# A change to a kernel

A Trainium2 kernel in Tile for eight cores. Each change is traced through the code before it is run; then its result is given, and at the end why.

## The inputs

From the reference program:

~~~python
kernel_name = 'mk_xattn_seq_d2_seqx_r4_8c29da'
~~~

The reference program's inputs, by name, type and shape, before any split over the cores:

~~~text
x: bfloat16 [2, 512, 320]
ctx_768: bfloat16 [2, 1024, 192]
L0_xattn_w_q: bfloat16 [320, 320]
L0_xattn_w_k: bfloat16 [192, 320]
L0_xattn_w_v: bfloat16 [192, 320]
L0_xattn_w_k_dis: bfloat16 [192, 320]
L0_xattn_w_v_dis: bfloat16 [192, 320]
L0_xattn_w_out: bfloat16 [320, 320]
L0_xattn_b_out: bfloat16 [320]
L1_xattn_Wq: bfloat16 [320, 320]
L1_xattn_Wk: bfloat16 [192, 320]
L1_xattn_Wv: bfloat16 [192, 320]
L1_xattn_Wo: bfloat16 [320, 320]
L1_xattn_bo: bfloat16 [320]
~~~

## The kernel

This version passes the check below.

~~~python
import contextlib
import concourse.bass as bass
from concourse import mybir
from concourse.kernels.custom_comms.operand import get_peer_info
from concourse.libnrt import PhysicalAddress, logical_to_physical_core_id
BF = mybir.dt.bfloat16
F32 = mybir.dt.float32
ALU = mybir.AluOpType
ACT = mybir.ActivationFunctionType
ET = mybir.EngineType
PS = bass.MemoryType.PSUM
EC = [(0, 112), (112, 112), (224, 96)]
SHIFT = 48.0
LOW, HIGH = 1e-33, 1e29
def input_shard_spec():
    return {
        "x": ("core_a", ("core_b", "hbm"), None),
        "ctx_768": ("core_a", None, None),
    }
def kernel(tc, ins, outs):
    nc = tc.nc
    out = outs[0]
    x, ctx = ins["x"], ins["ctx_768"]
    ctx0 = ctx[0, :, :]
    with (
        tc.tile_pool(name="const", bufs=1) as cp,
        tc.tile_pool(name="work", bufs=1) as wp,
        tc.tile_pool(name="pt", bufs=15) as ptp,
        tc.manual_schedule(),
        contextlib.ExitStack() as stack,
        contextlib.ExitStack() as kv_done,
    ):
        x_sb = cp.tile([128, 320], BF, name="x_sb")
        tok = cp.tile([128, 192], BF, name="tok")
        wq0 = cp.tile([112, 3, 320], BF, name="wq0")
        wkd = cp.tile([96, 2, 320], BF, name="wkd")
        wk0 = cp.tile([96, 2, 320], BF, name="wk0")
        wvd = cp.tile([96, 2, 320], BF, name="wvd")
        wv0 = cp.tile([96, 2, 320], BF, name="wv0")
        wout = cp.tile([80, 4, 320], BF, name="wout")
        ctx_sb = cp.tile([128, 2, 192], BF, name="ctx_sb")
        wk1 = cp.tile([96, 2, 384], BF, name="wk1")
        wq1 = cp.tile([112, 3, 384], BF, name="wq1")
        wv1 = cp.tile([96, 2, 320], BF, name="wv1")
        wo = cp.tile([128, 3, 320], BF, name="wo")
        b0 = cp.tile([128, 320], BF, name="b0")
        sel1 = cp.tile([128, 128], BF, name="sel1")
        sel0 = cp.tile([128, 128], BF, name="sel0")
        k_sl = [cp.tile([128, 3, 256], BF, name=f"k{d}") for d in range(4)]
        v_sl = [cp.tile([128, 2, 20, 17], BF, name=f"v{d}") for d in range(4)]
        every = cp.tile([128, 8, 320], BF, name="every")
        kbd = cp.tile([120, 3, 4, 48], BF, name="kbd")
        vbd = cp.tile([80, 4, 2, 48], BF, name="vbd")
        def rows(eng, t, w):
            eng.dma_start(out=t[:, 0:2, 0:320], in_=w[0:224, :].rearrange("(c p) e -> p c e", p=112))
            eng.dma_start(out=t[0:96, 2, 0:320], in_=w[224:320, :])
        def dcs(eng, t, w):
            eng.dma_start(out=t[:, :, 0:320], in_=w[:, :].rearrange("(c p) e -> p c e", p=96))
        zero = cp.tile([128, 512], BF, name="zero")
        ones = cp.tile([128, 512], BF, name="ones")
        ot = cp.tile([128, 3, 128], BF, name="ot")
        eps = cp.tile([128, 512], BF, name="eps")
        tot = cp.tile([128, 4], BF, name="tot")
        ident = cp.tile([128, 128], BF, name="ident")
        nc.vector.memset(zero[:], 0.0)
        nc.vector.memset(tok[64:128, :], 0.0)
        nc.vector.memset(tok[32:64, :], 0.0)
        nc.vector.memset(b0[:], 0.0)
        nc.scalar.preload_act_table_set("natural_log_exp_and_others")
        quarter = nc.scalar.partition_id() % 4
        nc.sync.dma_start(out=x_sb[:], in_=x[0, :, :])
        nc.gpsimd.dma_start(out=tok[0:32, :], in_=ctx0[0:32, :])
        nc.gpsimd.dma_start(out=tok[32:48, :], in_=ctx0[1008:1024, :])
        nc.gpsimd.memset(ident[:], 1.0)
        nc.gpsimd.affine_select(out=ident[:], in_=ident[:], compare_op=ALU.is_equal, fill=0.0, base=0,
                                pattern=[[-1, 128]], channel_multiplier=1)
        rows(nc.sync, wq0, ins["L0_xattn_w_q"])
        dcs(nc.sync, wkd, ins["L0_xattn_w_k_dis"])
        dcs(nc.sync, wk0, ins["L0_xattn_w_k"])
        dcs(nc.sync, wvd, ins["L0_xattn_w_v_dis"])
        dcs(nc.sync, wv0, ins["L0_xattn_w_v"])
        nc.sync.dma_start(out=wout[:], in_=ins["L0_xattn_w_out"][:, :].rearrange("(c p) e -> p c e", p=80))
        nc.vector.memset(ones[:], 1.0)
        mq = cp.tile([128, 8], F32, name="mq")
        nc.gpsimd.memset(mq[:], 1.0)
        nc.gpsimd.affine_select(out=mq[:], in_=mq[:], compare_op=ALU.is_ge, fill=0.0, base=0,
                                pattern=[[-16, 8]], channel_multiplier=1)
        nc.gpsimd.affine_select(out=mq[:], in_=mq[:], compare_op=ALU.is_ge, fill=0.0, base=15,
                                pattern=[[16, 8]], channel_multiplier=-1)
        mqp = cp.tile([128, 2], F32, name="mqp")
        m3 = cp.tile([120, 3], F32, name="m3")
        nc.gpsimd.memset(m3[:], 1.0)
        nc.gpsimd.affine_select(out=m3[:], in_=m3[:], compare_op=ALU.is_ge, fill=0.0, base=0,
                                pattern=[[-40, 3]], channel_multiplier=1)
        nc.gpsimd.affine_select(out=m3[:], in_=m3[:], compare_op=ALU.is_ge, fill=0.0, base=39,
                                pattern=[[40, 3]], channel_multiplier=-1)
        b16 = cp.tile([96, 6], BF, name="b16")
        nc.gpsimd.memset(b16[:], 2.0)
        nc.gpsimd.memset(b16[:, 2:3], 1.0)
        nc.gpsimd.memset(b16[:, 5:6], 1.0)
        nc.gpsimd.affine_select(out=b16[:], in_=b16[:], compare_op=ALU.is_ge, fill=0.0, base=0,
                                pattern=[[-16, 6]], channel_multiplier=1)
        nc.gpsimd.affine_select(out=b16[:], in_=b16[:], compare_op=ALU.is_ge, fill=0.0, base=15,
                                pattern=[[16, 6]], channel_multiplier=-1)
        nc.vector.memset(vbd[:, 2:4, :, :], 0.0)
        nc.vector.memset(ot[64:128, 0, :], 0.0)
        nc.vector.memset(ctx_sb[:, 0, 0:1], 0.0)
        nc.vector.memset(wo[64:128, 0, :], 0.0)
        nc.gpsimd.memset(eps[:].bitcast(F32), 0.0)
        nc.gpsimd.memset(eps[0:1, 0:340].rearrange("p (h d) -> p h d", d=17)[:, :, 16:17], 1e-36)
        nc.vector.memset(sel0[:], 0.0)
        nc.vector.memset(sel0[0:1, :], 1.0)
        nc.gpsimd.affine_select(out=sel1[:], in_=ones[:, 0:128], compare_op=ALU.is_equal, fill=0.0, base=-1,
                                pattern=[[0, 128]], channel_multiplier=1)
        nc.vector.memset(kbd[:, 0, 3, :], 0.0)
        nc.vector.memset(kbd[:, 1, 0, :], 0.0)
        nc.vector.memset(wk1[:, :, 320:384], 0.0)
        nc.vector.memset(wq1[:, :, 320:384], 0.0)
        nc.vector.memset(v_sl[0][:, :, :, 16:17], 1.0)
        nc.scalar.dma_start(out=ctx_sb[:], in_=ctx0[bass.ds(quarter * 256, 256), :].rearrange("(p b) c -> p b c", b=2))
        nc.sync.dma_start(out=b0[0:1, :], in_=ins["L0_xattn_b_out"][:].unsqueeze(0))
        nc.sync.dma_start(out=b0[1:2, :], in_=ins["L1_xattn_bo"][:].unsqueeze(0))
        dcs(nc.sync, wk1, ins["L1_xattn_Wk"])
        rows(nc.sync, wq1, ins["L1_xattn_Wq"])
        dcs(nc.sync, wv1, ins["L1_xattn_Wv"])
        def open_exchange():
            nonlocal kv
            nc.gpsimd.memset(every[:].rearrange("p r e -> p (r e)").bitcast(F32), 0.0)
            kv = kv_done.enter_context(tc.collective(
                replica_groups=[list(range(8))], sems=8,
                shared_outs=[t[:] for d in (1, 2, 3) for t in (k_sl[d], v_sl[d])] + [every[:]]))
            w1o = ins["L1_xattn_Wo"]
            nc.sync.dma_start(out=wo[0:64, 0, :], in_=w1o[0:64, :])
            for c, p0, p1 in ((1, 0, 64), (1, 64, 128), (2, 0, 64), (2, 64, 96), (2, 96, 128)):
                nc.sync.dma_start(out=wo[p0:p1, c, :], in_=w1o[128 * c - 64 + p0:128 * c - 64 + p1, :])
        kv = None
        xt = wp.tile([112, 3, 128], BF, name="xt")
        tokT = wp.tile([96, 2, 3, 16], BF, name="tokT")
        qt = wp.tile([120, 3, 128], BF, name="qt")
        e0t = wp.tile([96, 4, 128], BF, name="e0t")
        r0 = wp.tile([128, 4, 6], BF, name="r0")
        r16 = wp.tile([128, 4, 6, 16], BF, name="r16")
        p0 = wp.tile([96, 4, 128], BF, name="p0")
        vw = wp.tile([96, 4, 320], BF, name="vw")
        ctxT = wp.tile([96, 2, 256], BF, name="ctxT")
        x1t = wp.tile([112, 3, 128], BF, name="x1t")
        qp = wp.tile([128, 3, 2, 2, 64], BF, name="qp")
        def q1_mm(ps, m, qs=slice(0, 128)):
            for j in (0, 2, 1):
                n = EC[j][1]
                nc.tensor.matmul(ps, lhsT=wq1[0:n, j, m * 128:(m + 1) * 128], rhs=x1t[0:n, j, qs],
                                 start=j == 0, stop=j == 1)
        psX = stack.enter_context(tc.tile_pool(name="psX", bufs=2, space=PS))
        def mbank(shape, dt=F32):
            return psX.tile(shape, dt, name="m", tag="m")
        with tc.tile_pool(name="psF", bufs=2, space=PS) as psF, tc.tile_pool(name="psG", bufs=4, space=PS) as psG:
            def fbank(shape, dt=F32):
                return psF.tile(shape, dt, name="f", tag="f")
            def bank(shape, dt=F32):
                return psG.tile(shape, dt, name="g", tag="g")
            junk = mbank([128, 512])
            def warm(n, cols=512):
                for _ in range(n):
                    nc.tensor.matmul(junk[:, 0:cols], lhsT=zero[:, 0:128], rhs=zero[:, 0:cols], start=True, stop=True)
            warm(4)
            warm(1, 48)
            for j, (e0, n) in enumerate(EC):
                xps = bank([112, 128], BF)
                nc.tensor.transpose(xps[0:n, :], x_sb[:, e0:e0 + n], ident[:])
                (nc.vector.tensor_copy if j == 1 else nc.scalar.copy)(xt[0:n, j, :], xps[0:n, :])
            nc.vector.reduce_sum(mqp[:], mq[:].rearrange("p (a k) -> p k a", k=2), axis=mybir.AxisListType.X)
            open_exchange()
            warm(3, 128)
            HC = [(0, 120), (120, 120), (240, 80)]
            qps = [fbank([120, 2, 128]), fbank([80, 1, 128])]
            def q0_mm(j, ms):
                n = EC[j][1]
                for m in ms:
                    c0, w = HC[m]
                    nc.tensor.matmul(qps[m // 2][:, m % 2, :], lhsT=wq0[0:n, j, c0:c0 + w], rhs=xt[0:n, j, :],
                                     start=j == 0 and m != 1, stop=j == 2 and m != 0, skip_group_check=True)
            q0_mm(0, (0, 1))
            tps = bank([96, 2, 128], BF)
            for c in range(2):
                nc.tensor.transpose(tps[:, c, :], tok[:, c * 96:(c + 1) * 96], ident[:])
            nc.vector.tensor_copy(tokT[:], tps[:, :, 0:48].rearrange("p c (s t) -> p c s t", t=16))
            q0_mm(1, (0, 1))
            q0_mm(2, (0, 1))
            nc.scalar.copy(qt[:, 0:2, :], qps[0][:])
            DIS, ANAT = slice(0, 3, 2), slice(1, 2)
            def tok_mm(ps, w, c0, n, ts):
                for c in range(2):
                    nc.tensor.matmul(ps[:, ts, :], lhsT=w[:, c, c0:c0 + n], rhs=tokT[:, c, ts, :],
                                     start=c == 0, stop=c == 1)
            def spread(out, ps, n):
                rs = slice(0, 40 * n)
                k = out.shape[1]
                nc.vector.tensor_tensor(out, ps.rearrange("p m s t -> p m (s t)").unsqueeze(2).broadcast_to([40 * n, k, n, 48]),
                                        m3[rs, 0:n].unsqueeze(1).unsqueeze(3).broadcast_to([40 * n, k, n, 48]), op=ALU.mult)
            kps = [bank([w, 1, 3, 16]) for _, w in HC]
            def k0_chunk(m):
                c0, w = HC[m]
                tok_mm(kps[m][:, 0], wkd, c0, w, slice(0, 3))
                tok_mm(kps[m][:, 0], wk0, c0, w, ANAT)
                h0 = int(m == 1)
                spread(kbd[0:w, m:m + 1, h0:h0 + w // 40, :], kps[m][:], w // 40)
            k0_chunk(0)
            k0_chunk(1)
            for j in range(3):
                q0_mm(j, (2,))
            nc.scalar.copy(qt[0:80, 2, :], qps[1][:, 0, :])
            k0_chunk(2)
            del kps
            del qps
            PAIRS = [[(0, 0)], [(0, 2), (1, 0)], [(1, 2)], [(2, 0)]]
            def s0_mm(out, m, swap=False):
                for i, (c, b) in enumerate(PAIRS[m]):
                    w = HC[c][1]
                    k, q = kbd[0:w, c, b:b + 2, :].rearrange("p h t -> p (h t)"), qt[0:w, c, :]
                    if swap:
                        k, q = q, k
                    nc.tensor.matmul(out, lhsT=k, rhs=q, start=i == 0, stop=i == len(PAIRS[m]) - 1)
            def s0_half(hf):
                s = fbank([96, 2, 128])
                for i in range(2):
                    s0_mm(s[:, i, :], 2 * hf + i)
                nc.scalar.activation(e0t[:, 2 * hf:2 * hf + 2, :], s[:], ACT.Exp, scale=float(40 ** -0.5))
            def l_half(hf):
                for i in range(2 * hf, 2 * hf + 2):
                    nc.tensor.matmul(lps[hf][:, i - 2 * hf, :], lhsT=e0t[:, i, :], rhs=b16[:], start=True, stop=True)
            def recip(hf):
                ms = slice(2 * hf, 2 * hf + 2)
                with nc.allow_low_precision("bf16 softmax normaliser"):
                    nc.vector.reciprocal(r0[:, ms, :], lps.pop(hf)[:])
            def r_half(hf):
                ms = slice(2 * hf, 2 * hf + 2)
                nc.vector.tensor_copy(r16[:, ms, :, :], r0[:, ms, :].unsqueeze(3).broadcast_to([128, 2, 6, 16]))
            def v0_mm(ps, w, ms, ts):
                for i, m in enumerate(ms):
                    tok_mm(ps[:, i], w, m * 80, 80, ts)
            vps = [bank([80, 2, 3, 16]) for _ in range(2)]
            def v0_half(hf):
                ms = (2 * hf, 2 * hf + 1)
                v0_mm(vps[hf], wvd, ms, DIS)
                v0_mm(vps[hf], wv0, ms, ANAT)
            v0_half(0)
            s0_half(0)
            s0_half(1)
            spread(vbd[:, 0:2, :, :], vps[0][:], 2)
            v0_half(1)
            lps = {0: bank([128, 2, 6])}
            cps = [mbank([96, 2, 128], BF) for _ in range(2)]
            def ctx_copy(c):
                nc.scalar.copy(ctxT[:, c, :], cps.pop(0)[:].rearrange("p b k -> p (b k)"))
            for c in range(2):
                for b in range(2):
                    nc.tensor.transpose(cps[c][:, b, :], ctx_sb[:, b, c * 96:(c + 1) * 96], ident[:])
            ctx_copy(0)
            def k1_chunks(ms, bank=bank):
                ps = bank([128, len(ms), 256])
                for i, m in enumerate(ms):
                    for c in range(2):
                        nc.tensor.matmul(ps[:, i, :], lhsT=wk1[:, c, m * 128:(m + 1) * 128], rhs=ctxT[:, c, :],
                                         start=c == 0, stop=c == 1)
                return lambda: nc.scalar.copy(k_sl[0][:, ms[0]:ms[0] + len(ms), :], ps[:])
            def vw_block(m):
                ps = bank([96, 320])
                nc.tensor.matmul(ps[:], lhsT=vbd[:, m, :, :], rhs=wout[:, m, :], start=True, stop=True)
                nc.scalar.copy(vw[:, m, :], ps[:])
            def x1_mm(lhs, rhs, first=False, last=False, js=(0, 2, 1)):
                for j in js:
                    e0, n = EC[j]
                    nc.tensor.matmul(x1ps[j][0:n, :], lhsT=lhs(e0, n), rhs=rhs, start=first, stop=last,
                                     skip_group_check=True)
            def rb_half(hf, rb):
                for i in range(2):
                    nc.tensor.matmul(rb[:, i, :], lhsT=r16[:, 2 * hf + i, :, :], rhs=ident[:], start=True, stop=True)
                for i in range(2):
                    nc.vector.tensor_tensor(p0[:, 2 * hf + i, :], e0t[:, 2 * hf + i, :], rb[:, i, :], op=ALU.mult)
            l_half(0)
            vw_block(0)
            recip(0)
            spread(vbd[:, 2:4, :, :], vps[1][:], 2)
            r_half(0)
            del vps
            lps[1] = fbank([128, 2, 6])
            l_half(1)
            vw_block(1)
            recip(1)
            r_half(1)
            vw_block(2)
            vw_block(3)
            ctx_copy(1)
            x1ps = [fbank([112, 128]) for _ in range(2)]
            def x1_start(js):
                x1_mm(lambda e0, n: x_sb[:, e0:e0 + n], ident[:], first=True, js=js)
                x1_mm(lambda e0, n: b0[:, e0:e0 + n], sel0[:], js=js)
            x1_start((0,))
            rb_half(0, bank([96, 2, 128]))
            rb_half(1, mbank([96, 2, 128]))
            x1_start((1,))
            x1ps.append(bank([112, 128]))
            x1_start((2,))
            for m in range(4):
                x1_mm(lambda e0, n: vw[:, m, e0:e0 + n], p0[:, m, :], last=m == 3)
            for h in range(2):
                qs = slice(64 * h, 64 * h + 64)
                nc.vector.tensor_copy(x1t[:, 0, qs], x1ps[0][:, qs])
                nc.scalar.copy(x1t[0:96, 2, qs], x1ps[2][0:96, qs])
                nc.vector.tensor_copy(x1t[:, 1, qs], x1ps[1][:, qs])
            k1_chunks((0,))()
            k1_chunks((1,))()
            def q_out(ps, m, hs):
                n = hs.stop - hs.start
                nc.vector.tensor_tensor(
                    qp[:, m, hs, :, :].rearrange("p h a q -> p a h q"),
                    ps.rearrange("p (h q) -> p h q", h=n).unsqueeze(1).broadcast_to([128, 2, n, 64]),
                    mqp[:].unsqueeze(2).unsqueeze(3).broadcast_to([128, 2, n, 64]), op=ALU.mult)
            q1 = [mbank([128, 64]) for _ in range(2)]
            q1_mm(q1[0][:], 0, slice(0, 64))
            k1_chunks((2,))()
            q1_mm(q1[1][:], 0, slice(64, 128))
            q_out(q1[0][:], 0, slice(0, 1))
            q_out(q1[1][:], 0, slice(1, 2))
            q1.clear()
            def q_chunk(m):
                q1.append(mbank([128, 128]))
                q1_mm(q1[0][:], m)
            def q_copy(m):
                q_out(q1.pop()[:], m, slice(0, 2))
        def pa_of(arm, r):
            root = arm.logical - arm.logical % 8
            return PhysicalAddress.from_phys(
                logical_to_physical_core_id(root + r, arm.node_id_4, trn_type="TRN2"), node_id=arm.node_id_4)
        def send(cc, arm, r, dst, src, sem):
            peer = get_peer_info(arm.pa, pa_of(arm, r))
            cc.remote_dma(dst, src, remote_sem=sem, pid=peer.peer_pid, routing_id=peer.peer_routing_id,
                          dma_engine_mask=peer.peer_dma_mask)
        def arrivals(arm, src, dst):
            return bin(get_peer_info(pa_of(arm, src), pa_of(arm, dst)).peer_dma_mask).count("1")
        def exchange(i):
            sl = (k_sl, v_sl)[i]
            inc = set()
            for arm in tc.SwitchCoreId([ET.Pool], n=128):
                rank = arm.logical % 8
                for d in (1, 2, 3):
                    to = rank // 4 * 4 + (rank + d) % 4
                    send(kv, arm, to, sl[d][:], sl[0][:], kv.sems[3 * i + d - 1])
                    inc.add(arrivals(arm, rank, to))
            (inc,) = inc
            for d in (1, 2, 3):
                kv.wait_inc(kv.sems[3 * i + d - 1], inc, acquire=[sl[d][:]])
        exchange(0)
        flag = wp.tile([1, 2], mybir.dt.int32, name="flag")
        def count_safe(c, recip):
            parts, n = recip.shape
            safe = wp.tile([128, n], F32, name=f"safe{c}")
            nc.vector.tensor_scalar(safe[0:parts, :], recip, LOW, None, op0=ALU.is_ge)
            def second():
                with nc.allow_low_precision("a count up to 256"):
                    nc.vector.scalar_tensor_tensor(out=safe[0:parts, :], in0=recip, scalar=HIGH, in1=safe[0:parts, :],
                                                   op0=ALU.is_le, op1=ALU.mult, accum_out=tot[0:parts, c:c + 1])
            return second
        with tc.tile_pool(name="psS", bufs=2, space=PS, reuse_waits="tile") as psS:
            def v1_block(b):
                ps = mbank([128, 320])
                for c in range(2):
                    nc.tensor.matmul(ps[:], lhsT=ctxT[:, c, b * 128:(b + 1) * 128], rhs=wv1[:, c, :],
                                     start=c == 0, stop=c == 1)
                nc.vector.tensor_copy(v_sl[0][:, b, :, 0:16], ps[:].rearrange("p (h d) -> p h d", d=16))
            mine = wp.tile([128, 320], BF, name="mine")
            id2 = wp.tile([128, 64], BF, name="id2")
            nc.vector.tensor_tensor(id2[:], ident[:, 0:64], ident[:, 64:128], op=ALU.add)
            def rows_of(h):
                return slice(64 * h, 64 * h + 64)
            o, banks_o, fins = {}, [], []
            A, B, B2 = 0, 1, 2
            SPLIT = 208
            def fin_mm(i, lhs, w, cols=(0, 320), last=False):
                if i:
                    cols = (SPLIT, 320)
                nc.tensor.matmul(fins[i][:, 0:cols[1] - cols[0]], lhsT=lhs, rhs=w[:, cols[0]:cols[1]], start=False,
                                 stop=last, skip_group_check=True)
            def residual(part):
                lhs, w = ([(ident[:], x_sb), (ones[:, 0:128], b0)] + [(p0[:, m, :], vw[:, m, :]) for m in range(4)])[part]
                fin_mm(1, lhs, w)
            def residual_x1():
                fin_mm(0, sel1[:], b0)
                for j, (e0, n) in enumerate(EC):
                    nc.tensor.matmul(fins[0][:, e0:e0 + n], lhsT=x1t[0:n, j, :], rhs=ident[0:n, 0:n], start=False,
                                     stop=False, skip_group_check=True)
            def keep_warm(n, i=1):
                for _ in range(n):
                    nc.tensor.matmul(fins[i][:, 0:320 - SPLIT], lhsT=zero[:, 0:128], rhs=zero[:, 0:320 - SPLIT], start=False, stop=False,
                                     skip_group_check=True)
            def init_o(h, bank, n):
                nc.tensor.matmul(bank[:, 0:34 * n], lhsT=sel0[:], rhs=eps[:, 0:34 * n], start=True, stop=False,
                                 skip_group_check=True)
                o[h] = bank[:, 0:34 * n].rearrange("p (f a d) -> p f a d", a=2, d=17)
            def open_o():
                for h, n in ((A, 10), (B, 6)):
                    banks_o.append(mbank([128, 512]))
                    init_o(h, banks_o[h], n)
                fins.extend([banks_o[A][:, 136:456], banks_o[B][:, 204:204 + 320 - SPLIT]])
            halves = {h: {r: [(f, d, h) for f in range(r, 10, 4) for d in (1, 2, 3)] for r in range(4)} for h in (A, B)}
            def take(r, hs):
                q = [item for h in hs for item in halves[h][r]][:2]
                for item in q:
                    halves[item[2]][r].remove(item)
                return q
            banks = [[(f, 0, h)] for h in (A, B) for f in range(3)] + [[(f, 0, A), (f, 0, B)] for f in range(3, 10)]
            banks += [take(r, (A, B)) for r in (0, 2, 1, 3, 0, 1, 0, 2, 1, 3, 0, 2, 1, 3, 0, 1)]
            banks += [take(r, (B,)) for r in (2, 3, 0, 1, 0, 1, 2, 3, 0, 1, 2, 3, 0, 1)]
            sizes = [3] * 14 + [1]
            assert not any(q for h in halves.values() for q in h.values()) and len(banks) == sum(sizes)
            o_bf = wp.tile([128, 2, 10, 2, 16], BF, name="o_bf")
            nc.gpsimd.memset(ot[:].rearrange("p c q -> p (c q)").bitcast(F32), 0.0)
            nc.gpsimd.memset(o_bf[:].rearrange("p h f a d -> p (h f a d)").bitcast(F32), 0.0)
            rl = wp.tile([128, 2, 10], F32, name="rl")
            och = [(0, 64), (64, 128), (192, 128)]
            def flip(h, chs, ps, copy, first=False):
                for i, ch in enumerate(chs):
                    nc.tensor.matmul(ps[:, i, :], lhsT=o_bf[:, h, :, :, :].rearrange("p f a d -> p (f a d)")[
                        :, och[ch][0]:och[ch][0] + 128], rhs=id2[:], start=first, stop=True, skip_group_check=True)
                copy(ot[:, chs[0]:chs[-1] + 1, rows_of(h)], ps)
            def finish(ob, h, f0, n, c):
                fs = slice(f0, f0 + n)
                nc.vector.reciprocal(rl[:, h, fs], ob[:, :, 0, 16])
                for a in range(2):
                    rs = rows_of(a)
                    nc.vector.tensor_tensor(o_bf[rs, h, fs, a, :], ob[rs, :, a, 0:16],
                                            rl[rs, h, fs].unsqueeze(2).broadcast_to([64, n, 16]), op=ALU.mult)
                count_safe(c, rl[:, h, fs])()
            def add_counts(place, cols, first=False, last=False):
                for c in cols:
                    nc.tensor.matmul(place, lhsT=ones[:, 0:128], rhs=tot[:, c:c + 1], start=first and c == cols[0],
                                     stop=last and c == cols[-1], skip_group_check=True)
            def raise_flag(i, place):
                nc.vector.tensor_scalar(flag[:, i:i + 1], place[0:1, :], 128 * (34 + 10 * i) - 0.5, None, op0=ALU.is_lt)
            def pv(limit, hs):
                for h in hs:
                    for _ in range(min(limit, len(pend[h]))):
                        limit -= 1
                        f, d, p = pend[h].pop(0)
                        for b in range(2):
                            nc.tensor.matmul(o[h][:, f % 6 if h == B2 else f, :, :], lhsT=p[:, b, :],
                                             rhs=v_sl[d][:, b, 2 * f:2 * f + 2, :],
                                             start=False, stop=False, skip_group_check=True)
            def keep(items, p):
                for it, (f, d, h) in enumerate(items):
                    pend[B2 if h == B and f > 5 else h].append((f, d, p[:, it, :, :]))
            def a_flip():
                init_o(B2, banks_o[A], 4)
                residual_x1()
                flip(A, (0, 1, 2), banks_o[B][:, 316:508].rearrange("p (c q) -> p c q", q=64), nc.vector.tensor_copy)
            def a_out():
                for ch in range(3):
                    fin_mm(0, ot[:, ch, :], wo[:, ch, :], last=ch == 2)
                add_counts(banks_o[B][:, 508:509], (0, 1), last=True)
                raise_flag(0, banks_o[B][:, 508:509])
                nc.vector.tensor_copy(mine[rows_of(A), :], fins[0][0:64, :])
            def b_done():
                assert not pend[B]
                finish(o[B], B, 0, 6, 2)
            side = {0: [lambda: q_chunk(1), lambda: q_copy(1)], 1: [lambda: q_chunk(2)],
                    2: [lambda: q_copy(2), lambda: v1_block(0), lambda: v1_block(1), lambda: exchange(1)], 3: [open_o],
                    11: [lambda: finish(o[A], A, 0, 10, 1)], 12: [a_flip], 13: [a_out]}
            side.update({t: [lambda t=t: residual(t - 4)] for t in range(4, 10)})
            side[4].append(lambda: count_safe(0, r0[:].rearrange("p m g -> p (m g)"))())
            side[14] = [b_done]
            pend, late = {A: [], B: [], B2: []}, []
            pos = 0
            for t, n in enumerate(sizes):
                bs = banks[pos:pos + n]
                pos += n
                s = psS.tile([128, 3, 2, 2, 128], F32, name="s", tag="s")
                for it in range(2):
                    for b in range(2):
                        for i, items in enumerate(bs):
                            if it < len(items):
                                f, d, h = items[it]
                                rs = slice(32 * (f % 4), 32 * (f % 4) + 32)
                                nc.tensor.matmul(s[:, i, it, b, :], lhsT=k_sl[d][rs, f // 4, b * 128:(b + 1) * 128],
                                                 rhs=qp[rs, f // 4, h, :, :], start=True, stop=True,
                                                 tile_position=(32 * (f % 4), 0))
                p = ptp.tile([128, 3, 2, 2, 128], BF, name="p")
                its = len(bs[0])
                nc.scalar.activation(p[:, 0:n, 0:its, :, :], s[:, 0:n, 0:its, :, :], ACT.Exp, scale=0.25, bias=-SHIFT)
                if t > 3:
                    pv(7 if t < 13 else 9, (A, B) if t < 13 else (B, B2))
                for f in side.get(t, ()):
                    f()
                if 2 < t < 12:
                    keep_warm(4 if t < 11 else 2)
                for args in late:
                    keep(*args)
                late = [(items, p[:, i, :, :, :]) for i, items in enumerate(bs)]
            assert not pend[A]
            keep_warm(4, 0)
            pv(40, (B2,))
            ends = psS.tile([128, 3, 512], F32, name="ends", tag="s")
            flip(B, (0, 1), ends[:, 0, 0:128].rearrange("p (c q) -> p c q", q=64), nc.scalar.copy, first=True)
            for args in late:
                keep(*args)
            pv(4, (B2,))
            finish(o[B2], B, 6, 4, 3)
            add_counts(ends[:, 2, 0:1], (0, 1, 2), first=True)
            last = psS.tile([128, 3, 512], F32, name="last", tag="s")
            flip(B, (2,), last[:, 0, 0:64].unsqueeze(1), nc.scalar.copy, first=True)
            fin_mm(0, ot[:, 0, :], wo[:, 0, :], (0, SPLIT))
            add_counts(ends[:, 2, 0:1], (3,), last=True)
            raise_flag(1, ends[:, 2, 0:1])
            fin_mm(0, ot[:, 1, :], wo[:, 1, :], (0, SPLIT))
            for ch in range(2):
                fin_mm(1, ot[:, ch, :], wo[:, ch, :])
            for i in range(2):
                fin_mm(i, ot[:, 2, :], wo[:, 2, :], (0, SPLIT), last=True)
            nc.scalar.copy(mine[64:128, 0:SPLIT], fins[0][64:128, 0:SPLIT])
            nc.vector.tensor_copy(mine[64:128, SPLIT:320], fins[1][64:128, :])
        fixed = wp.tile([128, 320], BF, name="fixed")
        def flag_on(i, *engines):
            return nc.values_load(flag[:, i:i + 1], engines=engines, min_val=0, max_val=1,
                                  skip_runtime_bounds_check_because="it is the result of a comparison")
        with (
            tc.If(flag_on(1, ET.PE, ET.Activation, ET.DVE) != 0),
            tc.tile_pool(name="safe", bufs=1) as sp,
            tc.tile_pool(name="psA", bufs=1, space=PS) as psA,
            tc.tile_pool(name="psB", bufs=2, space=PS) as psB,
        ):
            def tmp(shape, dt=F32):
                return psB.tile(shape, dt, name="b", tag="b")
            sc = tmp([128, 24, 16])
            for m in range(4):
                s0_mm(sc[:, 6 * m:6 * m + 6, :].rearrange("p g t -> p (g t)"), m, swap=True)
            m0 = sp.tile([128, 24], F32, name="m0")
            e0 = sp.tile([128, 24, 16], F32, name="e0")
            pq = sp.tile([128, 24, 16], BF, name="pq")
            gate = sp.tile([128, 8, 3], F32, name="gate")
            nc.vector.memset(gate[:], 0.5)
            nc.vector.memset(gate[:, :, 2:3], 1.0)
            nc.vector.reduce_max(m0[:], sc[:], axis=mybir.AxisListType.X)
            nc.vector.tensor_tensor(e0[:], sc[:], m0[:].unsqueeze(2).broadcast_to([128, 24, 16]), op=ALU.subtract)
            nc.scalar.activation(e0[:], e0[:], ACT.Exp, scale=float(40 ** -0.5))
            nc.vector.reduce_sum(m0[:], e0[:], axis=mybir.AxisListType.X)
            nc.vector.reciprocal(m0[:], m0[:])
            nc.vector.tensor_tensor(m0[:], m0[:], gate[:].rearrange("p h g -> p (h g)"), op=ALU.mult)
            nc.vector.tensor_tensor(pq[:], e0[:], m0[:].unsqueeze(2).broadcast_to([128, 24, 16]), op=ALU.mult)
            p0s = sp.tile([96, 4, 128], BF, name="p0s")
            for m in range(4):
                t = tmp([96, 128], BF)
                nc.tensor.transpose(t[:], pq[:, 6 * m:6 * m + 6, :].rearrange("p g t -> p (g t)"), ident[:])
                nc.vector.tensor_copy(p0s[:, m, :], t[:])
            x1s = sp.tile([112, 3, 128], BF, name="x1s")
            for j, (c0, n) in enumerate(EC):
                t = tmp([112, 128])
                nc.tensor.matmul(t[0:n, :], lhsT=x_sb[:, c0:c0 + n], rhs=ident[:], start=True, stop=False)
                nc.tensor.matmul(t[0:n, :], lhsT=b0[:, c0:c0 + n], rhs=sel0[:], start=False, stop=False)
                for m in range(4):
                    nc.tensor.matmul(t[0:n, :], lhsT=vw[:, m, c0:c0 + n], rhs=p0s[:, m, :], start=False, stop=m == 3)
                nc.vector.tensor_copy(x1s[0:n, j, :], t[0:n, :])
            qs = sp.tile([128, 8, 128], BF, name="qs")
            pr = sp.tile([128, 8, 128], BF, name="pr")
            prT = sp.tile([128, 8, 128], BF, name="prT")
            top = sp.tile([128, 1], F32, name="top")
            os = sp.tile([128, 20, 16], BF, name="os")
            ots = sp.tile([128, 3, 128], BF, name="ots")
            nc.vector.memset(ots[64:128, 0, :], 0.0)
            o = psA.tile([128, 20, 17], F32, name="o")
            for h in range(20):
                if h % 8 == 0:
                    q = tmp([128, 128])
                    for j, (c0, n) in enumerate(EC):
                        nc.tensor.matmul(q[:], lhsT=wq1[0:n, j, h * 16:h * 16 + 128], rhs=x1s[0:n, j, :],
                                         start=j == 0, stop=j == 2)
                    nc.vector.tensor_tensor(qs[:], q[:].unsqueeze(1).broadcast_to([128, 8, 128]),
                                            mq[:].unsqueeze(2).broadcast_to([128, 8, 128]), op=ALU.mult)
                sc = psA.tile([128, 4, 256], F32, name="sc")
                for d in range(4):
                    nc.tensor.matmul(sc[:, d, :], lhsT=qs[:, h % 8, :], rhs=k_sl[d][:, h // 8, :], start=True, stop=True)
                nc.vector.reduce_max(top[:], sc[:].rearrange("p d k -> p (d k)"), axis=mybir.AxisListType.X)
                nc.vector.tensor_scalar(top[:], top[:], -0.25, None, op0=ALU.mult)
                nc.scalar.activation(pr[:].rearrange("p b k -> p (b k)"), sc[:].rearrange("p d k -> p (d k)"), ACT.Exp,
                                     scale=0.25, bias=top[:])
                t = tmp([128, 8, 128], BF)
                for b in range(8):
                    nc.tensor.transpose(t[:, b, :], pr[:, b, :], ident[:])
                nc.vector.tensor_copy(prT[:], t[:])
                for b in range(8):
                    nc.tensor.matmul(o[:, h, :], lhsT=prT[:, b, :], rhs=v_sl[b // 2][:, b % 2, h, :],
                                     start=h == 0 and b == 0, stop=b == 7, skip_group_check=True)
            rs = sp.tile([128, 20], F32, name="rs")
            nc.vector.reciprocal(rs[:], o[:, :, 16])
            nc.vector.tensor_tensor(os[:], o[:, :, 0:16], rs[:].unsqueeze(2).broadcast_to([128, 20, 16]), op=ALU.mult)
            for ch, (c0, n) in enumerate(och):
                t = tmp([128, 128], BF)
                nc.tensor.transpose(t[0:n, :], os[:].rearrange("p h d -> p (h d)")[:, c0:c0 + n], ident[:])
                nc.vector.tensor_copy(ots[0:n, ch, :], t[0:n, :])
            y = tmp([128, 320])
            nc.tensor.matmul(y[:], lhsT=ident[:], rhs=x_sb[:], start=True, stop=False)
            nc.tensor.matmul(y[:], lhsT=ones[:, 0:128], rhs=b0[:], start=False, stop=False)
            for m in range(4):
                nc.tensor.matmul(y[:], lhsT=p0s[:, m, :], rhs=vw[:, m, :], start=False, stop=False)
            for ch in range(3):
                nc.tensor.matmul(y[:], lhsT=ots[:, ch, :], rhs=wo[:, ch, :], start=False, stop=ch == 2)
            nc.vector.tensor_copy(fixed[:], y[:])
        out_v = out.rearrange("b (r p) e -> p (b r) e", p=128)
        for h in (A, B):
            rs = rows_of(h)
            for arm in tc.SwitchCoreId([ET.Pool], n=128):
                rank = arm.logical % 8
                with tc.If(flag_on(h, ET.Pool) != 0):
                    nc.gpsimd.tensor_copy(mine[rs, :], fixed[rs, :])
                if rank == 0:
                    kv.wait_inc(kv.sems[6 + h], sum(arrivals(arm, r, 0) for r in range(1, 8)), acquire=[every[rs, :, :]])
                else:
                    send(kv, arm, 0, every[rs, rank, :], mine[rs, :], kv.sems[6 + h])
            nc.sync.dma_start(out=out_v[rs, 0, :], in_=mine[rs, :])
            if h == A:
                nc.sync.dma_start(out=out_v[rs, 1:8, :], in_=every[rs, 1:8, :])
        kv_done.close()
        nc.scalar.dma_start(out=out_v[64:128, 1:8, :], in_=every[64:128, 1:8, :])
~~~

## The check

Each version is built for the chip and then run in the instruction-level simulator with its race detector on. The run must end, and the outputs must be finite and agree with the reference within bounds. A version can fail by a data race, a semaphore race, a deadlock, NaN or inf, wrong values, a read of memory that it has not written, or a refusal by the build. The simulator fills memory that was never written with NaN and refuses most reads of bytes that still belong to an earlier tile. Tile gives a tile its slot at its first write; tiles of one tag take their slots in the order in which the code first writes them, while other ready work may be reordered; a deadlock over slots is found when the kernel is built.

## Change 1, to the kernel above

~~~diff
--- before.py
+++ after.py
@@ -243,19 +243,26 @@
                 ms = (2 * hf, 2 * hf + 1)
                 v0_mm(vps[hf], wvd, ms, DIS)
                 v0_mm(vps[hf], wv0, ms, ANAT)
+            cps = [mbank([96, 2, 128], BF) for _ in range(2)]
+            def ctx_turn(c):
+                for b in range(2):
+                    nc.tensor.transpose(cps[c][:, b, :], ctx_sb[:, b, c * 96:(c + 1) * 96], ident[:])
+            def ctx_copy(copy, c):
+                copy(ctxT[:, c, :], cps.pop(0)[:].rearrange("p b k -> p (b k)"))
+            s0_half(0)
             v0_half(0)
-            s0_half(0)
+            ctx_turn(0)
             s0_half(1)
             spread(vbd[:, 0:2, :, :], vps[0][:], 2)
             v0_half(1)
+            v1 = vps[1][:].rearrange("p m s t -> p m (s t)")
+            nc.scalar.copy(vbd[0:40, 2:4, 0, :], v1[0:40])
+            nc.scalar.mul(vbd[:, 2:4, 1, :], v1, m3[0:80, 1:2])
             lps = {0: bank([128, 2, 6])}
-            cps = [mbank([96, 2, 128], BF) for _ in range(2)]
-            def ctx_copy(c):
-                nc.scalar.copy(ctxT[:, c, :], cps.pop(0)[:].rearrange("p b k -> p (b k)"))
-            for c in range(2):
-                for b in range(2):
-                    nc.tensor.transpose(cps[c][:, b, :], ctx_sb[:, b, c * 96:(c + 1) * 96], ident[:])
-            ctx_copy(0)
+            l_half(0)
+            ctx_turn(1)
+            ctx_copy(nc.vector.tensor_copy, 0)
+            del vps
             def k1_chunks(ms, bank=bank):
                 ps = bank([128, len(ms), 256])
                 for i, m in enumerate(ms):
@@ -277,26 +284,25 @@
                     nc.tensor.matmul(rb[:, i, :], lhsT=r16[:, 2 * hf + i, :, :], rhs=ident[:], start=True, stop=True)
                 for i in range(2):
                     nc.vector.tensor_tensor(p0[:, 2 * hf + i, :], e0t[:, 2 * hf + i, :], rb[:, i, :], op=ALU.mult)
-            l_half(0)
             vw_block(0)
             recip(0)
-            spread(vbd[:, 2:4, :, :], vps[1][:], 2)
             r_half(0)
-            del vps
             lps[1] = fbank([128, 2, 6])
             l_half(1)
             vw_block(1)
             recip(1)
+            rb0 = bank([96, 2, 128])
             r_half(1)
+            rb_half(0, rb0)
             vw_block(2)
             vw_block(3)
-            ctx_copy(1)
+            ctx_copy(nc.scalar.copy, 0)
+            del rb0
             x1ps = [fbank([112, 128]) for _ in range(2)]
             def x1_start(js):
                 x1_mm(lambda e0, n: x_sb[:, e0:e0 + n], ident[:], first=True, js=js)
                 x1_mm(lambda e0, n: b0[:, e0:e0 + n], sel0[:], js=js)
             x1_start((0,))
-            rb_half(0, bank([96, 2, 128]))
             rb_half(1, mbank([96, 2, 128]))
             x1_start((1,))
             x1ps.append(bank([112, 128]))
@@ -309,7 +315,6 @@
                 nc.scalar.copy(x1t[0:96, 2, qs], x1ps[2][0:96, qs])
                 nc.vector.tensor_copy(x1t[:, 1, qs], x1ps[1][:, qs])
             k1_chunks((0,))()
-            k1_chunks((1,))()
             def q_out(ps, m, hs):
                 n = hs.stop - hs.start
                 nc.vector.tensor_tensor(
@@ -318,8 +323,9 @@
                     mqp[:].unsqueeze(2).unsqueeze(3).broadcast_to([128, 2, n, 64]), op=ALU.mult)
             q1 = [mbank([128, 64]) for _ in range(2)]
             q1_mm(q1[0][:], 0, slice(0, 64))
+            k1_chunks((1,))()
+            q1_mm(q1[1][:], 0, slice(64, 128))
             k1_chunks((2,))()
-            q1_mm(q1[1][:], 0, slice(64, 128))
             q_out(q1[0][:], 0, slice(0, 1))
             q_out(q1[1][:], 0, slice(1, 2))
             q1.clear()
~~~

### Trace

1. Hunks in the diff's order.
 - Hunk 1a: `cps` (two tiles of tag "m") is created earlier. Its transposes become `ctx_turn(c)`, and `ctx_copy` becomes `ctx_copy(copy, c)`, writing `ctxT[:, c, :]` from `cps.pop(0)`.
 - Hunk 1b: `s0_half(0)` (tag "f") now precedes `v0_half(0)` (tag "g"). `ctx_turn(0)` comes between the two score halves.
 - Hunk 1c: the second `spread` into `vbd[:, 2:4]` becomes two ScalarE instructions reading `vps[1]` through the view `v1`.
 - Hunk 1d: `l_half(0)`, `ctx_turn(1)`, a VectorE `ctx_copy` and `del vps` come early.
 - Hunk 2: `rb0` is a "g" bank, and `rb_half(0, rb0)` comes before `vw_block(2)`. `ctx_copy(1)` becomes `ctx_copy(nc.scalar.copy, 0)`.
 - Hunks 3 and 4: `k1_chunks((1,))` moves behind the first `q1_mm`, and the second `q1_mm` moves ahead of `k1_chunks((2,))`.

2. Does the early `cps` upset tag "m", which has two slots? First writes run junk, cps0, cps1, rb1, q1[0], q1[1].
 - junk and cps0 hold the two slots. cps1 takes junk's slot; junk's last use is `warm(3, 128)`, earlier on TensorE.
 - rb1 needs cps0, which the VectorE copy frees.
 - q1[0] needs cps1, which the ScalarE `ctx_copy` frees; it is issued after the `vw_block(3)` copy.
 - q1[1] needs rb1, freed by the `p0` products.
 No freeing access depends on the tile that waits for it, so this tag has no cycle.

3. Tag "f", two slots: qps0, qps1, s half 0, s half 1, lps[1], x1ps[0], x1ps[1].
 - s half 0 needs qps0, freed by `nc.scalar.copy(qt[:, 0:2, :], qps[0][:])`; s half 1 needs qps1, freed by the next `qt` copy. Both stand before.
 - lps[1] follows the first Exp.
 - x1ps[0] follows the second Exp, and x1ps[1] follows `recip(1)`.
 The move of `s0_half(0)` ahead of `v0_half(0)` changes another tag's relative place only.

4. Tag "g", four slots: xps 0, 1, 2 in g0 to g2, tps g3, kps 0, 1, 2 in g0 to g2, vps0 g3, vps1 g0, lps[0] g1, vw0 g2, vw1 g3, rb0 g0, vw2 g1, vw3 g2, x1ps[2] g3, then the k1 banks from g0.
 - rb0 in g0 waits for the ScalarE copy and mul of `v1`, issued before the vw0 copy.
 - vw2 in g1 waits for `recip(0)`, already issued on VectorE.
 - `k1_chunks((0,))` in g0 waits for the two `p0` products of `rb_half(0, rb0)`; those need only r16 and the rb0 matmuls.
 Could the lingering name `v1` pin vps1 in g0? `junk` also stays bound in the printed code to the end while both "m" slots are reused, so a bound name alone does not hold a slot. No deadlock follows.

5. Is the replacement of `spread` equal to it? `v1` is [80, 2, 48].
 - The old form multiplied by m3[0:80, 0:2]: head 0 keeps partitions 0 to 39, head 1 keeps 40 to 79.
 - New: `nc.scalar.copy(vbd[0:40, 2:4, 0, :], v1[0:40])` writes head 0 on 0 to 39. Partitions 40 to 79 of head 0 stay at zero from `nc.vector.memset(vbd[:, 2:4, :, :], 0.0)`.
 - `m3[0:80, 1:2]` is 1.0 on partitions 40 to 79 and 0 on 0 to 39, so head 1 comes out right.
 Both start at partition 0. ScalarE may read fp32 PSUM and takes a per-partition scale operand, as the Trainium skill's ScalarE page describes. The memset, the mask and these writes touch tracked tiles, so Tile orders them. The values agree.

6. Does `l_half(0)` have its inputs? It reads `e0t[:, 0:2]`, written by the Exp of `s0_half(0)`, and `b16`, written by GpSimd at the head. `lps` is bound one line above. `rb_half(0, rb0)` reads `r16` half 0 (after `r_half(0)`) and `e0t` half 0. `rb0` is passed as a tile, matmuls write both `rb[:, i, :]`, and the multiplies read one PSUM operand each. These hold.

7. Now the two `ctx_copy` calls, run by hand.
 - `cps` begins as [cps0, cps1]. `ctx_turn(0)` fills cps0 with columns 0 to 95 of `ctx_sb`; `ctx_turn(1)` fills cps1 with columns 96 to 191, before any pop, so `cps[1]` exists.
 - First call, `ctx_copy(nc.vector.tensor_copy, 0)`: it pops cps0 and writes `ctxT[:, 0, :]`.
 - Second call, `ctx_copy(nc.scalar.copy, 0)`: it pops cps1, and c is 0, so it writes `ctxT[:, 0, :]` again.
 The old second call was `ctx_copy(1)`. Does any other line write `ctxT[:, 1, :]`? `ctxT` occurs in its allocation, in `ctx_copy`, in `k1_chunks` and in `v1_block`; the last two only read. `ctxT[:, 1, :]` has no writer left.

8. Who reads it first? `k1_chunks((0,))` runs c in 0, 1 with `rhs=ctxT[:, c, :]`. At c = 1 TensorE reads 96 partitions by 256 bf16 elements that nothing wrote. `ctxT` lives in pool "work" with bufs=1 under its own name, so no earlier tile held those bytes; they are never-written memory and hold the simulator's NaN fill. Tile's tracking cannot help, since there is no write to order against. Even with finite bytes, `ctxT[:, 0, :]` would hold the second half of the channels against the first half's weights.

9. What follows if the run goes on: NaN enters `k_sl[0]` through `k1_chunks`, then `exchange(0)` sends it to the peers and the scores turn NaN. `v1_block` reads the same half.

10. Remaining hunks. q1[0] and q1[1] both hold a bank before `q_out`, and q1[1] waits only for rb1. The `k1_chunks` order puts `k_sl[0]` chunks 0, 1, 2 all before `exchange(0)`. Nothing further is found there.

11. Weighing: slots, the ScalarE spread and the reorderings hold. The missing write of `ctxT[:, 1, :]` is certain on every schedule and every core. It is met first at the c = 1 matmul of `k1_chunks((0,))`, as a read of never-written SBUF. NaN on the way (E) is the same fault seen one step later; the read itself ranks first. The forecast is a failure by an unwritten read.

Verdict before the run: it reads memory that it has not written, or goes out of bounds (chance of passing: 2 in 100).

### Result

The version read memory that it had not written, or went out of bounds.

~~~text
concourse.bass_interp.WorkerFailure: Worker process crashed during simulation: 1 (exit code 1), 2 (exit code 1), 3 (exit code 1), 4 (exit code 1), 5 (exit code 1), 6 (exit code 1), 7 (exit code 1), 8 (exit code 1)
Worker 1 raised RuntimeError: Attempt to read data for sbuf tensor ctxT_202 (id: 51) accessed memory that's uninitialized
(The other workers' errors are in this exception's `raised`, and on stderr.)
~~~

## Trying a fix

Steps 7 and 8 of the trace already found it: the message's `ctxT_202` is the tile `ctxT`, whose half `[:, 1, :]` has no writer. The 0 in `ctx_copy(nc.scalar.copy, 0)` is at fault, so it becomes 1. All eight workers crashed; only worker 1's message is printed.

~~~diff
--- before.py
+++ after.py
@@ -297,5 +297,5 @@
             vw_block(2)
             vw_block(3)
-            ctx_copy(nc.scalar.copy, 0)
+            ctx_copy(nc.scalar.copy, 1)
             del rb0
             x1ps = [fbank([112, 128]) for _ in range(2)]
~~~

The first call pops `cps[0]` into `ctxT[:, 0, :]`, and the second now pops the tile of `ctx_turn(1)` into `ctxT[:, 1, :]`, both before `k1_chunks((0,))` reads them. No slot, space or count changes, and the slot order already passed the build. What remains is a wrong value or race that the early crash hid, for instance in the ScalarE form of the spread; steps 5 and 6 hold, so that risk is small. Chance of passing: 94 in 100.

The patched version passed the check.

The run confirms the cause: with one digit changed, all of the check passes, so no race, slot fault or wrong value was hidden behind the read (the patched version was not run on a chip). The patch cures the fault and gives up nothing: the early VectorE copy and every reordering stay, though no run tested those hunks alone. Taking `cps[c]` in the body of `ctx_copy` would not be enough by itself: the second call would still pass 0, and `ctxT[:, 1, :]` would still have no writer.

## Why change 1 failed

The rule is that every byte that a matmul reads must have been written; it comes from the check. Tile orders a read of a tracked tile behind the writes that the code makes before it, and supplies none that is missing. Before the change, `ctx_copy(0)` and `ctx_copy(1)` gave each half one write.

A chip would be harmed too (not run): by the code, K and V of layer 1 would use the second channel half with the first half's weights, plus stale SBUF bytes.

The trace in hindsight. The forecast was right. Step 7 decided it, by running both pops by hand, and step 8 named the first reader. The message supports the tensor, though it does not say which instruction read it; likely it is the matmul of step 8, since the other reads, in the later calls of `k1_chunks` and in `v1_block`, are issued after it.

Recounted: the "m", "f" and "g" first-write lists of steps 2 to 4 agree with the code, and so does the mask of step 5. Step 4's "those need only r16 and the rb0 matmuls" leaves out `e0t`, which the `p0` products also read and which step 6 names as written before.

The failing version was built and reached the simulator, and a deadlock over slots is found at the build, so its build already bore out steps 2 to 4 on that point. It did not settle the values of the ScalarE replacement of `spread` in step 5. The patched version keeps those lines and passes the check, which settles them for the simulator only. Step 9's spread of NaN was not run, as the read was refused first. Step 4's remark on `v1` argues from `junk`, not from a stated rule.

To carry over. When a helper that pops its source from a list gains a parameter and its calls are rewritten, list for each call the source popped and the destination index passed, and check that every slice read later still has a writer.
